# A change to a kernel

A Trainium2 kernel in raw Bass. Each change is traced through the code before it is run; then its result is given, and at the end why.

## The inputs

From the reference program:

~~~python
kernel_name = 'mk_gnn_preln_d4_gnn_r32_7aa908'
~~~

The reference program's inputs, by name, type and shape:

~~~text
x: float32 [1024, 128]
src: int32 [16384]
dst: int32 [16384]
edge_weight: float32 [16384]
L0_gnn_Wm1: float32 [256, 256]
L0_gnn_bm1: float32 [256]
L0_gnn_Wm2: float32 [256, 256]
L0_gnn_bm2: float32 [256]
L0_gnn_Wn1: float32 [512, 512]
L0_gnn_bn1: float32 [512]
L0_gnn_Wn2: float32 [512, 128]
L0_gnn_bn2: float32 [128]
L1_gnn_W0: float32 [128, 128]
L1_gnn_a_src0: float32 [4, 32]
L1_gnn_a_dst0: float32 [4, 32]
L1_gnn_b0: float32 [128]
L1_gnn_W1: float32 [128, 128]
L1_gnn_a_src1: float32 [4, 32]
L1_gnn_a_dst1: float32 [4, 32]
L1_gnn_b1: float32 [128]
L1_gnn_W2: float32 [128, 128]
L1_gnn_a_src2: float32 [4, 32]
L1_gnn_a_dst2: float32 [4, 32]
L1_gnn_b2: float32 [128]
L1_gnn_ln0_g: float32 [128]
L1_gnn_ln0_b: float32 [128]
L1_gnn_ln1_g: float32 [128]
L1_gnn_ln1_b: float32 [128]
L2_gnn_W: float32 [128, 128]
L2_gnn_b: float32 [128]
L3_gnn_W1: float32 [128, 128]
L3_gnn_b1: float32 [128]
L3_gnn_W2: float32 [128, 128]
L3_gnn_b2: float32 [128]
~~~

## The kernel

This version passes the check below. Parts that the changes do not touch are left out, as marked.

~~~python
from contextlib import ExitStack
import concourse.bass as bass
from concourse import mybir
from concourse.alu_op_type import AluOpType as ALU
P = 128
N, E, D = 1024, 16384, 128
NB = N // P
T = E // P
F2 = 2 * D
PAIR = 2 * P
NPAIR = E // PAIR + NB
NCH = 2 * NPAIR
NASK = NPAIR + 2
HEADS, C = 4, 32
CAP = 10
LN_EPS = 1e-5
SLOPE = 0.2
FRAC = 1.0 / 1024.0
FAR = -1e30
BANK = 512
fp32, bf16, fp16 = mybir.dt.float32, mybir.dt.bfloat16, mybir.dt.float16
i32, u32, i16 = mybir.dt.int32, mybir.dt.uint32, mybir.dt.int16
# ... lines 23 to 26 left out
        self.eng, self.sem, self.count, self.base = eng, sem, 0, 0
# ... lines 28 to 31 left out
def gnn_kernel(nc, I, out):
    ctx = ExitStack()
    with ctx:
        sems = {}
        def S(name):
            if name not in sems:
                sems[name] = ctx.enter_context(nc.semaphore(name))
            return sems[name]
        def sb(name, shape, dt=fp32):
            return ctx.enter_context(nc.sbuf_tensor(name, shape, dt))
        PS = ctx.enter_context(nc.psum_tensor("PS", [P, 8 * BANK], fp32))
        def bank(k, n=1):
# ... lines 44 to 50 stand in the diff
        notbefb = sb("notbefb", [P, P], bf16)
        ones = sb("ones", [P, P])
        onesb = sb("onesb", [P, P], bf16)
        x = sb("x", [P, NB, D])
        srci = sb("srci", [P, T], i32)
# ... lines 56 to 63 stand in the diff
        bm2r = sb("bm2r", [1, F2])
        h = sb("h", [P, NB, D + 1])
        hn = sb("hn", [P, NB, D])
        hnT = sb("hnT", [P, N])
        ssq = sb("ssq", [P, NB])
        nrm = sb("nrm", [P, NB])
        Ur = sb("Ur", [P, NB, D + 1])
        hT = sb("hT", [P, N])
        bst = sb("bst", [P, NB, 6])
        bmv = sb("bmv", [P, NB, 2])
        ve = sb("ve", [P, NB])
        sd = sb("sd", [P, NB])
        rstd = sb("rstd", [P, NB])
        rt = sb("rt", [P, NB])
        BT = sb("BT", [P, NB, N])
        bflat = BT[:].rearrange("p b n -> p (b n)")
        PQ = bflat[:, NB * N // 2:NB * N].rearrange("p (b t f) -> p b t f", b=NB, t=2)
# ... lines 81 to 89 stand in the diff
        pb = sb("pb", [P, NB])
        off = sb("off", [P, NB])
        pos = sb("pos", [P, T])
        posi = sb("posi", [P, T], i32)
        loi = sb("loi", [P, T], i32)
# ... lines 95 to 103 stand in the diff
        sew0 = sb("sew0", [P, NCH])
        sewv = sb("sewv", [P, NCH])
        sewb = sb("sewb", [P, NCH], bf16)
        ssrc = sb("ssrc", [P, NCH], i32)
# ... lines 108 to 110 left out
        srcl = sb("srcl", [P, NCH])
        dstf = sb("dstf", [P, NCH])
        valid = sb("valid", [P, NCH])
        rngp = sb("rngp", [P, 2, NCH])
        rngm = sb("rngm", [P, 2, NCH])
        rngf = sb("rngf", [P, 2, NPAIR])
        rngi = sb("rngi", [P, NPAIR], i32)
# ... lines 118 to 148 stand in the diff
        Acols = sb("Acols", [P, 3, 2 * HEADS])
# ... lines 150 to 176 stand in the diff
        b31 = sb("b31", [P, 1])
        b32 = sb("b32", [P, D])
        HP = msum[:].rearrange("p i n -> p (i n)").bitcast(bf16)[:, 0:3 * NB * (D + 1)]\
# ... lines 180 to 182 left out
        zT = TT[0]
        block = ctx.enter_context(nc.Block())
        @block.sync
        def _(eng):
            eng.dma_start(x[:], I["x"].rearrange("(b p) f -> p b f", p=P)).then_inc(S("x_loaded"), 16)
            eng.dma_start(srci[:], I["src"].rearrange("(p t) -> p t", t=T)).then_inc(S("edges_loaded"), 16)
            eng.dma_start(dsti[:], I["dst"].rearrange("(p t) -> p t", t=T)).then_inc(S("edges_loaded"), 16)
            eng.dma_start(ew, I["edge_weight"].rearrange("(p t) -> p t", t=T)).then_inc(S("edges_loaded"), 16)
            eng.dma_start(Wm1[:], I["L0_gnn_Wm1"].rearrange("(k p) n -> p k n", p=P)).then_inc(S("wm_loaded"), 16)
            eng.dma_start(Wm2[:], I["L0_gnn_Wm2"].rearrange("(k p) n -> p k n", p=P)).then_inc(S("wm_loaded"), 16)
            eng.dma_start(bm1[:], I["L0_gnn_bm1"].partition_broadcast(P)).then_inc(S("wm_loaded"), 16)
            eng.dma_start(bm2[:], I["L0_gnn_bm2"].rearrange("(a n) -> a n", a=1)).then_inc(S("wm_loaded"), 16)
            for l in range(3):
                eng.dma_start(Wg[:, l, :], I[f"L1_gnn_W{l}"]).then_inc(S("wg_loaded"), 16)
                for i, a in enumerate(("src", "dst")):
                    eng.dma_start(acol[:, l, i:i + 1], I[f"L1_gnn_a_{a}{l}"].rearrange("h (c o) -> (h c) o", o=1))\
# ... lines 199 to 206 stand in the diff
            eng.dma_start(Qtab.rearrange("(b p) f -> p b f", p=P), PQ[:, :, 1, :]).then_inc(S("tables_stored"), 16)
            eng.wait_ge(S("tables_stored"), 32)
            eng.dma_start(Wn2[:], I["L0_gnn_Wn2"].rearrange("(k p) n -> p k n", p=P)).then_inc(S("wn_loaded"), 16)
            for k in range(4):
                eng.dma_start(bn1[:, k:k + 1], I["L0_gnn_bn1"][k * P:(k + 1) * P].rearrange("(p o) -> p o", o=1))\
                   .then_inc(S("wn_loaded"), 16)
            eng.dma_start(bn2[:], I["L0_gnn_bn2"].partition_broadcast(P)).then_inc(S("wn_loaded"), 16)
            eng.dma_start(b2[:], I["L2_gnn_b"].partition_broadcast(P)).then_inc(S("w3_loaded"), 16)
            eng.dma_start(W3[:, 0, :], I["L3_gnn_W1"]).then_inc(S("w3_loaded"), 16)
            eng.dma_start(W3[:, 1, :], I["L3_gnn_W2"]).then_inc(S("w3_loaded"), 16)
            eng.dma_start(b31[:], I["L3_gnn_b1"].rearrange("(p o) -> p o", o=1)).then_inc(S("w3_loaded"), 16)
            eng.dma_start(b32[:], I["L3_gnn_b2"].partition_broadcast(P)).then_inc(S("w3_loaded"), 16)
            eng.wait_ge(S("gathers_over"), 1)
            eng.wait_ge(S("kept_out"), NB)
            eng.dma_start(Wn1, I["L0_gnn_Wn1"].rearrange("(k p) n -> p k n", p=P)).then_inc(S("wn_loaded"), 16)
# ... lines 222 to 225 left out
        def _(eng):
# ... lines 227 to 255 left out
            g.partition_all_reduce(rngm[:].rearrange("p a c -> p (a c)"), rngp[:].rearrange("p a c -> p (a c)"),
                                   P, bass.bass_isa.ReduceOp.max).then_inc(S("spans_reduced"), 1)
# ... lines 258 to 265 left out
                eng.wait_ge(S("slot0_landed"), 64 * i + 64)
                g.sem_inc(S("gathered"), 1)
            eng.wait_ge(S("slot1_landed"), 64 * rounds)
# ... lines 269 to 274 stand in the diff
            def layernorm(k):
                eng.wait_ge(S(f"{k}_var"), 1)
                a.activation(sd[:], ve[:], ACT.Sqrt).then_inc(S(f"{k}_sd"), 1)
            layernorm("ln0")
# ... lines 279 to 284 left out
            a.activation(hT[:], bank(0, 2), ACT.Copy).then_inc(S("ln0_hT"), 1)
# ... lines 286 to 290 left out
            for b in range(NB):
                a.activation(hn[:, b, :], h[:, b, 0:D], ACT.Copy, scale=nrm[:, b:b + 1]).then_inc(S("hn_ready"), 1)
            eng.wait_ge(S("hn_Tp"), 1)
            a.activation(hnT[:], bank(0, 2), ACT.Copy).then_inc(S("hnT_ready"), 1)
            for b in range(NB):
                eng.wait_ge(S("sim_done"), b + 1)
                a.activation(Esim[:, b, :], bank(2 + b % 2), ACT.Exp).then_inc(S("esim_ready"), 1)
            for b in range(NB):
                eng.wait_ge(S("u_done"), b + 1)
                a.activation(Ur[:, b, :], bank(b % 2)[:, 0:D + 1], ACT.Copy).then_inc(S("u_ready"), 1)
            eng.wait_ge(S("WgT_done"), 1)
            a.activation(WgT[:].rearrange("p l f -> p (l f)"), bank(4), ACT.Copy).then_inc(S("WgT_ready"), 1)
            a.activation(Wx[:, :, 0:D], Wg[:, 0:3, :], ACT.Copy).then_inc(S("Wx_ready"), 1)
# ... lines 304 to 309 left out
            a.activation(m1T[:].rearrange("p k e -> p (k e)"), bank(6), ACT.Relu).then_inc(S("m1_ready"), 1)
            def scaled_onehots(g):
# ... lines 312 to 315 left out
                a.activation(OHs32[:], OHs[:], ACT.Copy).then_inc(S("scaled_ready"), 1)
            with eng.Fori(0, NB) as b:
                g0 = eng.value_load(tabs[0:1, bass.ds(b, 1)], min_val=0, max_val=NPAIR - 2)
                end = eng.value_load(tabs[0:1, bass.ds(b + NB, 1)], min_val=1, max_val=NPAIR - 1)
                with eng.Fori(g0, end) as g:
# ... lines 321 to 324 left out
                    a.activation(m2s[:].rearrange("p k e -> p (k e)"), bank(7), ACT.Relu).then_inc(S("m2_ready"), 1)
                    eng.wait_ge(S("t_done"), g + 2)
                    a.activation(m1T[:].rearrange("p k e -> p (k e)"), bank(6), ACT.Relu).then_inc(S("m1_ready"), 1)
# ... lines 328 to 330 left out
                a.activation(msum[:, :, bass.ds(b * P, P)], bank(4)[:, 0:F2].rearrange("p (f n) -> p f n", f=2),
                             ACT.Copy)\
                    .then_inc(S("msum_out"), 1)
            for b in range(NB):
                eng.wait_ge(S("SKT_done"), b + 1)
                a.activation(SKT[:, :, b * P:(b + 1) * P],
                             bank(6 + b % 2).bitcast(bf16).rearrange("p (j n) -> p j n", j=NB), ACT.Copy,
                             scale=1.0 / FRAC).then_inc(S("SKT_ready"), 1)
# ... lines 339 to 344 stand in the diff
                a.activation(n1T[:, m, half * BANK:(half + 1) * BANK], bank(6 + i % 2), ACT.Relu, bias=bn1[:, m:m + 1])\
                    .then_inc(S("n1_ready"), 1)
# ... lines 347 to 385 stand in the diff
            transposed("ln5")
            eng.wait_ge(S("w3_loaded"), 80)
            for half in range(2):
                eng.wait_ge(S("z_done"), half + 1)
                a.activation(zT[:, half * BANK:(half + 1) * BANK], bank(6 + half), ACT.Relu, bias=b31[:])\
                    .then_inc(S("z_ready"), 1)
        @block.vector
        def _(eng):
            v = nc.vector
            link = Chain(eng, S("vector_chain"))
            def link_all(send):
                for b in range(NB):
                    last = send(b)
                link(last)
            def layernorm(k, src, dst, relu=True):
                link_all(lambda b: v.bn_stats(bst[:, b, :], src[:, b, :]))
                link_all(lambda b: v.bn_aggr(bmv[:, b, :], bst[:, b, :]))
                v.tensor_scalar(ve[:], bmv[:, :, 1], LN_EPS, None, ALU.add).then_inc(S(f"{k}_var"), 1)
                eng.wait_ge(S(f"{k}_sd"), 1)
                link(v.reciprocal(rstd[:], sd[:]))
                link(v.tensor_tensor(rt[:], rstd[:], rstd[:], ALU.mult))
                link(v.tensor_tensor(rt[:], rt[:], ve[:], ALU.mult))
                link(v.tensor_scalar(rt[:], rt[:], -0.5, 1.5, ALU.mult, ALU.add))
                link(v.tensor_tensor(rstd[:], rstd[:], rt[:], ALU.mult))
                link_all(lambda b: v.tensor_scalar(dst[:, b, 0:D], src[:, b, :], bmv[:, b, 0:1], rstd[:, b:b + 1],
# ... lines 411 to 416 stand in the diff
            link(v.memset(bm2p[:], 0.0))
            link(v.memset(h[:, :, D:D + 1], 1.0))
            eng.wait_ge(S("x_loaded"), 16)
            layernorm("ln0", x, h)
# ... lines 421 to 423 left out
            link_all(lambda b: v.tensor_scalar(H[:, b, :], blkf[:], float(b), None, ALU.is_equal))
# ... lines 425 to 434 left out
            v.tensor_copy(identb[:], ident[:]).then_inc(S("consts"), 1)
# ... lines 436 to 449 left out
            v.reciprocal(nrm[:], nrm[:]).then_inc(S("norms_inverted"), 1)
            eng.wait_ge(S("wg_loaded"), 16 * 17)
# ... lines 452 to 483 left out
            for t in range(T):
                u = t % RING
                if t >= RING:
                    eng.wait_ge(S("sort_free"), t - RING + 1)
# ... lines 488 to 491 left out
            eng.wait_ge(S("sort_free"), T)
# ... lines 493 to 495 left out
            v.tensor_scalar(sdst, paired(skey), N - 1, None, ALU.bitwise_and).then_inc(S("indices_ready"), 1)
            v.tensor_scalar(gsrc, paired(ssrc), 0, None, ALU.max).then_inc(S("indices_ready"), 1)
            v.tensor_copy(sewv[:], bank(5)[:, NCH:2 * NCH]).then_inc(S("sort_read"), 1)
# ... lines 499 to 505 left out
            v.tensor_tensor(rngp[:, 0, :], sew0[:], valid[:], ALU.mult).then_inc(S("spans_masked"), 1)
# ... lines 507 to 523 left out
            v.tensor_tensor(MS[:], G[:, 0, 0, :, :], G[:, 0, 1, :, :], ALU.add).then_inc(S("msg_ready"), 1)
# ... lines 525 to 550 left out
            v.tensor_tensor(MS[:], G[:, 1, 0, :, :], G[:, 1, 1, :, :], ALU.add).then_inc(S("msg_ready"), 1)
            with eng.Fori(0, NB) as b:
                g0 = eng.value_load(tabs[0:1, bass.ds(b, 1)], min_val=0, max_val=NPAIR - 2)
                end = eng.value_load(tabs[0:1, bass.ds(b + NB, 1)], min_val=1, max_val=NPAIR - 1)
                with eng.Fori(g0, end) as g:
# ... lines 556 to 571 left out
                    for k in range(2):
                        last = v.tensor_scalar(OHs[:, k, :], iotaN[:, 0:P], srcl[:, bass.ds(2 * g + 2 + k, 1)], None,
                                               ALU.is_equal)
                    last.then_inc(S("src_onehots"), 1)
                    eng.wait_ge(S("counts_added"), g + 2)
# ... lines 577 to 588 stand in the diff
            link(v.tensor_scalar(rden[:], rden[:], -1.0, None, ALU.mult))
            eng.wait_ge(S("SKT_done"), 1)
# ... lines 591 to 596 stand in the diff
            every = lambda ap: ap.unsqueeze(1).to_broadcast([P, NB, D])
            nodes = lambda k: bank(k, 2).rearrange("p (b f) -> p b f", f=D)
# ... lines 599 to 667 stand in the diff
                link(v.tensor_copy(HP[:, k, :, :], h[:] if k == 0 else Ur[:]))
                if k < 2:
                    link(v.tensor_tensor(Ur[:], h[:] if k == 0 else Ur[:], HP[:, k, :, :], ALU.subtract))
            v.tensor_copy(rank[:], rden[:, 0:2]).then_inc(S("HP_ready"), 1)
            eng.wait_ge(S("mean_done"), 1)
            link_all(lambda b: v.tensor_copy(cnt[:, b:b + 1],
                                             bank(4 + b // 3)[:, b % 3 * EXT + D:b % 3 * EXT + D + 1]))
            link(v.tensor_scalar(none[:], cnt[:], 1.0, -1.0, ALU.min, ALU.mult))
# ... lines 676 to 691 left out
            v.tensor_tensor(hT[:], hT[:], bank(4, 2), ALU.add).then_inc(S("wsum_ready"), 1)
# ... lines 693 to 696 left out
        def _(eng):
            t = nc.tensor
            def transpose_nodes(src, banks):
                for b in range(NB):
                    last = t.transpose(PS[:, banks * BANK + b * P:banks * BANK + (b + 1) * P], src[:, b, 0:D], ident[:])
                return last
# ... lines 703 to 705 left out
            t.matmul(bank(6)[:, NB:2 * NB], ones[:], tot[:], start=True, stop=True).then_inc(S("prefixed"), 1)
# ... lines 707 to 710 left out
            for b in range(NB):
                if b >= 2:
                    eng.wait_ge(S("PQ_ready"), b - 1)
                to = bank(2 + b % 2)
                t.matmul(to[:, 0:F2], hT[:, b * P:(b + 1) * P], Wm1[:, 0, :], start=True, stop=True)
                t.matmul(to[:, F2:2 * F2], hT[:, b * P:(b + 1) * P], Wm1[:, 1, :], start=True, stop=False)
                t.matmul(to[:, F2:2 * F2], ones[0:1, :], bm1[0:1, :], start=False, stop=True).then_inc(S("PQ_done"), 1)
# ... lines 718 to 723 left out
            def matched(b):
# ... lines 725 to 727 left out
                for i, m in enumerate(others):
                    col = b % (NB // 2) * P
# ... lines 730 to 732 left out
            for i in range(T):
                eng.wait_ge(S("sort_onehots"), i + 1)
                t.matmul(bank(5)[:, 0:2 * NCH], OHlo[:, i % RING, :], KV[:, i % RING, :, :].rearrange("p k c -> p (k c)"),
                         start=(i == 0), stop=(i == T - 1)).then_inc(S("sort_free"), 1)
# ... lines 737 to 748 left out
                if i == 96:
                    eng.wait_ge(S("wg_loaded"), 16 * 17)
# ... lines 751 to 772 left out
            def second_layer(k):
                to = bank(7)[:, k * F2:(k + 1) * F2]
# ... lines 775 to 789 left out
            with eng.Fori(0, NB) as b:
# ... lines 791 to 825 left out
                eng.wait_ge(S("counts_out"), b + 1)
# ... lines 827 to 843 left out
            for i in range(8):
                m, half = divmod(i, 2)
                if i >= 2:
                    eng.wait_ge(S("n1_ready"), i - 1)
                for c in range(4):
                    src = hT[:] if c == 0 else catT[c - 1]
                    last = t.matmul(bank(6 + i % 2), Wn1[:, c, m * P:(m + 1) * P], src[:, half * BANK:(half + 1) * BANK],
# ... lines 851 to 853 left out
            for b in range(NB):
                for m in range(4):
# ... lines 856 to 933 stand in the diff
                    for k in range(3):
                        w = D + 1 if k == 0 else D
                        last = t.matmul(bank(4 + b // 3)[:, b % 3 * EXT:b % 3 * EXT + w],
# ... lines 937 to 940 left out
            transpose_nodes(Y, 0).then_inc(S("agg_Tp"), 1)
# ... lines 942 to 982 left out
~~~

## The check

Each version is built for the chip and then run in the instruction-level simulator with its race detector on. The run must end, and the outputs must be finite and agree with the reference within bounds. A version can fail by a data race, a semaphore race, a deadlock, NaN or inf, wrong values, a read of memory that it has not written, or a refusal by the build. The simulator fills memory that was never written with NaN and refuses most reads of bytes that still belong to an earlier tile. The race detector takes semaphore waits and drains, with what follows from them, as order. Queue order serves between TensorE's matmuls and transposes, except in the row-tile case below; on another engine it does not order a compute instruction's write after an earlier compute instruction's read, whatever the distance. It also counts as data races, when nothing orders them, two engines on one PSUM bank and 32-partition quadrant, reads included; two matmuls from different row tiles of one tiling mode into one bank and quadrant; and two Pool instructions in which different Q7 cores both read or both write the same 16 partitions, the cores being counted from each operand's start partition. A wait on an engine's compute instruction covers its earlier compute instructions. Most reads of SBUF or PSUM bytes last written under another tensor's name are refused, padding included.

## Change 1, to the kernel above

~~~diff
--- before.py
+++ after.py
@@ -44,7 +44,8 @@
             return PS[:, k * BANK:(k + n) * BANK]
         pid = sb("pid", [P, 1])
         iota = sb("iota", [P, NCH])
-        iotaN = sb("iotaN", [P, N], fp16)
+        early = sb("early", [P, 2, 2 * F2])
+        iotaN = early[:, 0, :].bitcast(fp16)
         ident = sb("ident", [P, P])
         before = sb("before", [P, P])
         beforeb = sb("beforeb", [P, P], bf16)
@@ -56,8 +57,8 @@
         dsti = sb("dsti", [P, T], i32)
         carried = sb("carried", [P, 2, T])
         key, ew = carried[:, 0, :], carried[:, 1, :]
-        Wm1 = sb("Wm1", [P, 2, F2])
-        Wm2 = sb("Wm2", [P, 2, F2])
+        Wm = sb("Wm", [P, 2, 2, F2])
+        Wm1, Wm2 = Wm[:, 0, :, :], Wm[:, 1, :, :]
         bm1 = sb("bm1", [P, F2])
         bm2 = sb("bm2", [1, F2])
         bm2p = sb("bm2p", [P, F2], bf16)
@@ -81,9 +82,12 @@
         Esim = bflat[:, 0:NB * N // 2].rearrange("p (b n) -> p b n", b=NB)
         blki = sb("blki", [P, T], i32)
         blkf = sb("blkf", [P, T])
-        H = sb("H", [P, NB, T])
-        cs = sb("cs", [P, NB, T])
-        onesT = sb("onesT", [P, NB * T], bf16)
+        CT = sb("CT", [P, NB, N])
+        cflat = CT[:].rearrange("p b n -> p (b n)")
+        H = cflat[:, 0:N].rearrange("p (b t) -> p b t", b=NB)
+        cs = cflat[:, N:2 * N].rearrange("p (b t) -> p b t", b=NB)
+        onesT = cflat[:, 2 * N:2 * N + N // 2].bitcast(bf16)
+        CThigh = CT[:].bitcast(bf16).rearrange("p b (n t) -> p b n t", t=2)[:, :, :, 1]
         tot = sb("tot", [P, NB])
         npf = sb("npf", [P, NB])
         npi = sb("npi", [P, NB], i32)
@@ -95,9 +99,10 @@
         lo = sb("lo", [P, T])
         hi = sb("hi", [P, T])
         RING = 4
-        m2s = sb("m2s", [P, 2, F2])
+        late = sb("late", [P, 2, 2 * F2])
+        m2s = late[:, 0, :].rearrange("p (k f) -> p k f", k=2)
         OHlo = m2s[:].rearrange("p k f -> p (k f)").rearrange("p (r n) -> p r n", r=RING)
-        KV = sb("KV", [P, RING, 2, NCH])
+        KV = cflat[:, 3 * N:3 * N + RING * 2 * NCH].rearrange("p (r k c) -> p r k c", r=RING, k=2)
         tabs = sb("tabs", [P, 2 * NB + 1], i32)
         skey = sb("skey", [P, NCH], i32)
         sew = sb("sew", [P, 3, NCH])
@@ -118,31 +123,32 @@
         nfrom = sb("nfrom", [P, NPAIR])
         stg = sb("stg", [P, 2, 4], u32)
         G = sb("G", [P, 2, 2, 2, F2])
-        MS = sb("MS", [P, 2, F2])
-        m1T = sb("m1T", [P, 4, P])
-        OHs = sb("OHs", [P, 2, P], bf16)
-        OHs32 = sb("OHs32", [P, 2, P])
+        edge = sb("edge", [P, 2, 2 * F2])
+        MS = edge[:, 0, :].rearrange("p (k f) -> p k f", k=2)
+        m1T = edge[:, 1, :].rearrange("p (k e) -> p k e", k=4)
+        hots = sb("hots", [P, N], bf16)
+        OHs = hots[:, 0:PAIR].rearrange("p (k n) -> p k n", k=2)
+        OHe = hots[:, PAIR:N].rearrange("p (k j n) -> p k j n", k=2, j=3)
+        scratch = sb("scratch", [P, 2, PAIR])
+        OHs32, prod = (scratch[:, i, :].rearrange("p (k n) -> p k n", k=2) for i in range(2))
         OHc = sb("OHc", [P, 2, P], fp16)
-        OHe = sb("OHe", [P, 2, 3, P], bf16)
         OHd = sb("OHd", [P, 2, N + P], bf16)
-        prod = sb("prod", [P, 2, P])
         rank = sb("rank", [P, 2])
         keepv = sb("keepv", [P, 2])
         msum = sb("msum", [P, 2, N])
-        CT = sb("CT", [P, NB, N], i16)
         sqj = sb("sqj", [P, D])
         cntf = sb("cntf", [P, N])
         zeros = hn[:].rearrange("p b f -> p (b f)").bitcast(bf16)
         Ptab = nc.dram_tensor("Ptab", [N, F2], fp32, kind="Internal").ap()
         Qtab = nc.dram_tensor("Qtab", [N, F2], fp32, kind="Internal").ap()
         Wn1 = G[:].rearrange("p s t k f -> p (s t k f)").rearrange("p (k n) -> p k n", k=4)
-        Wn2 = sb("Wn2", [P, 4, D])
+        Wn2 = late[:, 1, :].rearrange("p (k n) -> p k n", k=4)
         bn1 = sb("bn1", [P, 4])
         bn2 = sb("bn2", [P, D])
         catT = [msum[:, 0, :], msum[:, 1, :], hnT[:]]
         n1T = sb("n1T", [P, 4, N])
         SK = n1T[:].rearrange("p m n -> p (m n)").bitcast(bf16).rearrange("p (b n) -> p b n", b=NB)
-        Wg = sb("Wg", [P, 4, D])
+        Wg = early[:, 1, :].rearrange("p (k n) -> p k n", k=4)
         WgT = sb("WgT", [P, 4, D])
         acol = sb("acol", [P, 3, 2])
         headm = sb("headm", [P, HEADS])
@@ -150,27 +156,36 @@
         EXT = D + 2 * HEADS
         Wx = sb("Wx", [P, 3, EXT])
         bg = sb("bg", [P, 3, D])
-        lng = sb("lng", [P, 2, D])
-        lnb = sb("lnb", [P, 2, D])
+        lng = sb("lng", [P, 2])
+        lnb = sb("lnb", [P, 2])
         identb = sb("identb", [P, P], bf16)
         HX = sb("HX", [P, NB, HEADS, C + 1])
         AL = sb("AL", [P, NB, 2 * HEADS])
         Sx = sb("Sx", [P, NB, HEADS])
-        zl = sb("zl", [P, NB, HEADS])
-        lz = sb("lz", [P, NB, HEADS])
         Aall = sb("Aall", [P, NB, HEADS])
-        Ball = sb("Ball", [P, NB, HEADS])
+        nmr = sb("nmr", [P, NB])
+        s2n = sb("s2n", [P, NB, HEADS])
         s8 = sb("s8", [P, NB, HEADS])
         s2 = sb("s2", [P, NB, HEADS])
         rden = sb("rden", [P, NB])
         mask = n1T[:].rearrange("p m n -> p (m n)").bitcast(bf16).rearrange("p (b n) -> p b n", b=NB)
         SKT = sb("SKT", [P, NB, N], bf16)
-        TT = [H[:].rearrange("p b t -> p (b t)"), cs[:].rearrange("p b t -> p (b t)")]
-        Eb = [cntf[:], hnT[:]]
-        EC = [G[:, i, :, :, :].rearrange("p t k f -> p (t k f)") for i in range(2)]
-        Brow = msum
-        junk = [OHd[:, i, 0:N] for i in range(2)]
-        OT = KV[:].rearrange("p r k c -> p (r k c)")[0:C + 1, 0:N]
+        RINGS = 3
+        TT = [early[:].rearrange("p i f -> p (i f)"), late[:].rearrange("p i f -> p (i f)"),
+              Ur[:].rearrange("p b f -> p (b f)")[:, 0:N]]
+        Eb = [cntf[:], hnT[:], Wm[:].rearrange("p w k f -> p (w k f)")]
+        EC = [G[:, i, :, :, :].rearrange("p t k f -> p (t k f)") for i in range(2)]\
+            + [edge[:].rearrange("p i f -> p (i f)")]
+        Crow = msum
+        junk = [hots[:], scratch[:].rearrange("p i f -> p (i f)").bitcast(bf16)]
+        UNITS = HEADS * NB
+        Srow = lambda hd: 0 if hd == 0 else 6
+        Arow = lambda hd: 2 + 2 * (hd % 2)
+        on_dve = lambda n: n >= UNITS - NB and n % 2 == 1
+        POOLED = sum(not on_dve(n) for n in range(UNITS))
+        pooled = lambda n: sum(not on_dve(m) for m in range(n))
+        held = lambda n: n - pooled(n)
+        OT = OHd[:].rearrange("p k n -> p (k n)").bitcast(fp32)[0:C + 1, 0:N]
         Y = hn
         b2 = sb("b2", [P, D])
         W3 = sb("W3", [P, 2, D])
@@ -199,8 +214,10 @@
                        .then_inc(S("wg_loaded"), 16)
                 eng.dma_start(bg[:, l, :], I[f"L1_gnn_b{l}"].partition_broadcast(P)).then_inc(S("wg_loaded"), 16)
             for l in range(2):
-                eng.dma_start(lng[:, l, :], I[f"L1_gnn_ln{l}_g"].partition_broadcast(P)).then_inc(S("wg_loaded"), 16)
-                eng.dma_start(lnb[:, l, :], I[f"L1_gnn_ln{l}_b"].partition_broadcast(P)).then_inc(S("wg_loaded"), 16)
+                eng.dma_start(lng[:, l:l + 1], I[f"L1_gnn_ln{l}_g"].rearrange("(p o) -> p o", o=1))\
+                   .then_inc(S("wg_loaded"), 16)
+                eng.dma_start(lnb[:, l:l + 1], I[f"L1_gnn_ln{l}_b"].rearrange("(p o) -> p o", o=1))\
+                   .then_inc(S("wg_loaded"), 16)
             eng.dma_start(Wg[:, 3, :], I["L2_gnn_W"]).then_inc(S("wg_loaded"), 16)
             eng.wait_ge(S("PQ_ready"), NB)
             eng.dma_start(Ptab.rearrange("(b p) f -> p b f", p=P), PQ[:, :, 0, :]).then_inc(S("tables_stored"), 16)
@@ -269,6 +286,15 @@
             g.sem_inc(S("gathered"), 1)
             eng.wait_ge(S("slot0_landed"), 64 * rounds)
             g.sem_inc(S("gathers_over"), 1)
+            for l in range(3):
+                for n in range(UNITS):
+                    if on_dve(n):
+                        continue
+                    eng.wait_ge(S("gat_exp"), POOLED * l + pooled(n) + 1)
+                    if n >= RINGS:
+                        eng.wait_ge(S("gat_pv"), UNITS * l + n - RINGS + 1)
+                    g.tensor_tensor(EC[n % RINGS], Eb[pooled(n) % RINGS], CT[:, n % NB, :], ALU.mult)\
+                     .then_inc(S("gat_ec"), 1)
         @block.scalar
         def _(eng):
             a = nc.scalar
@@ -339,6 +365,7 @@
             eng.wait_ge(S("catT_done"), 1)
             a.activation(catT[2], bank(4, 2), ACT.Copy).then_inc(S("catT_ready"), 1)
             eng.wait_ge(S("wn_loaded"), 16 * 7)
+            eng.wait_ge(S("loops_added"), 1)
             for i in range(8):
                 m, half = divmod(i, 2)
                 eng.wait_ge(S("n1_done"), i + 1)
@@ -347,39 +374,64 @@
             def transposed(k):
                 eng.wait_ge(S(f"{k}_Tp"), 1)
                 a.activation(hT[:], bank(0, 2), ACT.Copy).then_inc(S(f"{k}_hT"), 1)
+            def to_gat(k, gain, shift):
+                eng.wait_ge(S(f"{k}_scaled"), 1)
+                for b in range(NB // 2, NB):
+                    a.activation(h[:, b, 0:D], (x if k == "ln1" else Y)[:, b, :], ACT.Identity, bias=nmr[:, b:b + 1],
+                                 scale=rstd[:, b:b + 1]).then_inc(S("normed_act"), 1)
+                for half in range(2):
+                    eng.wait_ge(S(f"{k}_Tp"), half + 1)
+                    a.activation(hT[:, half * BANK:(half + 1) * BANK], bank(half), ACT.Relu, bias=shift, scale=gain)\
+                        .then_inc(S(f"{k}_hT"), 1)
             layernorm("ln1")
-            transposed("ln1")
+            to_gat("ln1", 1.0, 0.0)
             for l in range(3):
-                k = f"g{l}"
+                def distances(hd):
+                    eng.wait_ge(S("gat_rowD_done"), HEADS * l + hd + 1)
+                    a.activation(Crow[:, hd % 2, :], bank(Arow(hd), 2), ACT.Copy, scale=SLOPE - 1.0)\
+                        .then_inc(S("gat_rowC"), 1)
+                distances(0)
                 eng.wait_ge(S("gat_ext_done"), l + 1)
                 for i, nb in enumerate((3, 3, 2)):
                     ext = bank(4 + i)[:, 0:nb * EXT].rearrange("p (b c) -> p b c", c=EXT)
+                    a.activation(AL[:, 3 * i:3 * i + nb, :], ext[:, :, D:EXT], ACT.Copy)
                     a.activation(HX[:, 3 * i:3 * i + nb, :, 0:C], ext[:, :, 0:D].rearrange("p b (h c) -> p b h c", c=C),
-                                 ACT.Copy)
-                    a.activation(AL[:, 3 * i:3 * i + nb, :], ext[:, :, D:EXT], ACT.Copy).then_inc(S("gat_ext"), 1)
+                                 ACT.Copy).then_inc(S("gat_ext"), 1)
+                distances(1)
                 def sums_out(hd):
-                    eng.wait_ge(S("gat_pv"), HEADS * NB * l + NB * (hd + 1))
                     if hd:
                         eng.wait_ge(S("sumsT"), HEADS * l + hd)
-                    a.activation(OT, bank(6, 2)[0:C + 1, :], ACT.Copy).then_inc(S("sums"), 1)
-                for hd in range(HEADS):
-                    if hd >= 2:
-                        eng.wait_ge(S("gat_tt"), HEADS * NB * l + NB * (hd - 1))
-                    eng.wait_ge(S("gat_rowB_done"), HEADS * l + hd + 1)
-                    a.activation(Brow[:, hd % 2, :], bank(4, 2), ACT.Copy).then_inc(S("gat_rowB"), 1)
-                    for j in range(NB):
-                        n = NB * hd + j
-                        if hd and j == 1:
-                            sums_out(hd - 1)
-                        eng.wait_ge(S("gat_tt"), HEADS * NB * l + n + 1)
-                        if n >= 2:
-                            eng.wait_ge(S("gat_ec"), HEADS * NB * l + n - 1)
-                        a.activation(Eb[n % 2], TT[n % 2], ACT.Exp, bias=s2[:, j, hd:hd + 1])\
-                            .then_inc(S("gat_exp"), 1)
+                    eng.wait_ge(S("gat_pv_half"), HEADS * l + hd + 1)
+                    a.activation(OT[:, 0:BANK], bank(0)[0:C + 1, :], ACT.Copy).then_inc(S("sums"), 1)
+                    eng.wait_ge(S("gat_pv"), UNITS * l + NB * (hd + 1))
+                    a.activation(OT[:, BANK:N], bank(1)[0:C + 1, :], ACT.Copy).then_inc(S("sums"), 1)
+                def exponentials(n):
+                    eng.wait_ge(S("gat_bounded"), POOLED * l + pooled(n) + 1)
+                    a.activation(Eb[pooled(n) % RINGS], Eb[pooled(n) % RINGS], ACT.Exp, bias=1.0, scale=-1.0)\
+                        .then_inc(S("gat_exp"), 1)
+                for n in range(UNITS):
+                    hd, j = divmod(n, NB)
+                    eng.wait_ge(S("gat_tt"), UNITS * l + n + 1)
+                    if on_dve(n):
+                        if held(n):
+                            eng.wait_ge(S("gat_ec_dve"), (UNITS - POOLED) * l + held(n))
+                        a.activation(bank(6, 2), TT[n % RINGS], ACT.Exp, bias=s2[:, j, hd:hd + 1])\
+                            .then_inc(S("gat_exp_dve"), 1)
+                    else:
+                        if pooled(n) >= RINGS:
+                            eng.wait_ge(S("gat_ec"), POOLED * l + pooled(n) - RINGS + 1)
+                        a.activation(Eb[pooled(n) % RINGS], TT[n % RINGS], ACT.Relu, bias=s2n[:, j, hd:hd + 1], scale=-1.0)\
+                            .then_inc(S("gat_bounded"), 1)
+                    if n and not on_dve(n - 1):
+                        exponentials(n - 1)
+                    if hd and j == 3:
+                        sums_out(hd - 1)
+                    if hd and j == 4 and hd + 1 < HEADS:
+                        distances(hd + 1)
                 sums_out(HEADS - 1)
                 if l < 2:
                     layernorm(f"ln{l + 2}")
-                    transposed(f"ln{l + 2}")
+                    to_gat(f"ln{l + 2}", lng[:, l:l + 1], lnb[:, l:l + 1])
             layernorm("ln4")
             transposed("agg")
             layernorm("ln5")
@@ -411,6 +463,20 @@
                                                    ALU.subtract, ALU.mult))
                 if relu:
                     v.tensor_scalar(dst[:, :, 0:D], dst[:, :, 0:D], 0.0, None, ALU.max).then_inc(S(f"{k}_h"), 1)
+            def to_gat(k, src):
+                link_all(lambda b: v.bn_aggr(bmv[:, b, :], bst[:, b, :]))
+                v.tensor_scalar(ve[:], bmv[:, :, 1], LN_EPS, None, ALU.add).then_inc(S(f"{k}_var"), 1)
+                eng.wait_ge(S(f"{k}_sd"), 1)
+                link(v.reciprocal(rstd[:], sd[:]))
+                link(v.tensor_tensor(rt[:], rstd[:], rstd[:], ALU.mult))
+                link(v.tensor_tensor(rt[:], rt[:], ve[:], ALU.mult))
+                link(v.tensor_scalar(rt[:], rt[:], -0.5, 1.5, ALU.mult, ALU.add))
+                link(v.tensor_tensor(rstd[:], rstd[:], rt[:], ALU.mult))
+                v.scalar_tensor_tensor(nmr[:], bmv[:, :, 0], -1.0, rstd[:], ALU.mult, ALU.mult)\
+                    .then_inc(S(f"{k}_scaled"), 1)
+                for b in range(NB // 2):
+                    v.tensor_scalar(h[:, b, 0:D], src[:, b, :], bmv[:, b, 0:1], rstd[:, b:b + 1],
+                                    ALU.subtract, ALU.mult).then_inc(S("normed_dve"), 1)
             link(v.memset(ones[:], 1.0))
             link(v.memset(onesb[:], 1.0))
             link(v.memset(onesT[:], 1.0))
@@ -577,12 +643,13 @@
                     for k in range(2):
                         v.tensor_scalar(OHd[:, k, 0:N], iotaN[:], dstf[:, bass.ds(2 * g + 2 + k, 1)], None, ALU.is_equal)
                 eng.wait_ge(S("pair_done"), end + 1)
-                v.tensor_copy(cntf[:], bank(0, 2)).then_inc(S("counts_out"), 1)
+                ct = CT[:, bass.ds(b, 1), :].rearrange("p o n -> p (o n)")
+                whole = cntf[:, 0:N // 2].bitcast(i16)
+                v.tensor_scalar(ct, bank(0, 2), 1.0, None, ALU.mult).then_inc(S("counts_out"), 1)
                 eng.wait_ge(S("counts_out"), b + 1)
-                ct = CT[:, bass.ds(b, 1), :].rearrange("p o n -> p (o n)")
-                v.tensor_copy(ct, cntf[:]).then_inc(S("ct_out"), 1)
+                v.tensor_scalar(whole, ct, 1.0, None, ALU.mult).then_inc(S("ct_out"), 1)
                 eng.wait_ge(S("ct_out"), b + 1)
-                v.tensor_tensor(SK[:, bass.ds(b, 1), :].rearrange("p o n -> p (o n)"), cntf[:], ct, ALU.subtract)\
+                v.tensor_tensor(SK[:, bass.ds(b, 1), :].rearrange("p o n -> p (o n)"), ct, whole, ALU.subtract)\
                     .then_inc(S("kept_out"), 1)
                 eng.wait_ge(S("kept_out"), b + 1)
             link(v.reciprocal(rden[:], Ur[:, :, D]))
@@ -591,6 +658,7 @@
             for b in range(NB):
                 v.scalar_tensor_tensor(hn[:, b, :], Ur[:, b, 0:D], rden[:, b:b + 1], h[:, b, 0:D], ALU.mult, ALU.add)\
                     .then_inc(S("u_final"), 1)
+            link_all(lambda b: v.tensor_tensor(CT[:, b, :], CT[:, b, :], SK[:, b, :], ALU.subtract))
             link_all(lambda b: v.tensor_tensor(CT[:, b, b * P:(b + 1) * P], CT[:, b, b * P:(b + 1) * P], ident[:],
                                                ALU.add))
             v.tensor_copy(rank[:], rden[:, 0:2]).then_inc(S("loops_added"), 1)
@@ -599,69 +667,80 @@
             eng.wait_ge(S("n2_done"), 1)
             link(v.tensor_tensor(Ur[:, :, 0:D], nodes(0), every(bn2[:]), ALU.add))
             link(v.scalar_tensor_tensor(x[:], Ur[:, :, 0:D], 0.0, x[:], ALU.max, ALU.add))
-            layernorm("ln1", x, h)
+            link_all(lambda b: v.bn_stats(bst[:, b, :], x[:, b, :]))
+            to_gat("ln1", x)
             for i in range(NB):
                 eng.wait_ge(S("maskT_done"), i + 1)
-                v.tensor_scalar(mask[:, i, :], bank(2 * (i % 2)).bitcast(i16), 0.5, FAR, ALU.is_lt, ALU.mult)\
+                v.tensor_scalar(mask[:, i, :], bank(2 + i % 2).bitcast(i16), 0.5, FAR, ALU.is_lt, ALU.mult)\
                     .then_inc(S("mask_ready"), 1)
             eng.wait_ge(S("mask_ready"), NB)
             for l in range(3):
-                k = f"g{l}"
-                for hd in range(HEADS):
+                def maxima(hd, blocks):
                     eng.wait_ge(S("gat_rowS_done"), HEADS * l + hd + 1)
-                    for i in range(NB):
+                    for i in blocks:
                         n = NB * hd + i
                         if n >= 2:
-                            eng.wait_ge(S("gat_smax"), HEADS * NB * l + n - 1)
-                        v.tensor_tensor_reduce(junk[n % 2], bank(2 * (hd % 2), 2), mask[:, i, :], 1.0, 2 * FAR,
+                            eng.wait_ge(S("gat_smax"), UNITS * l + n - 1)
+                        v.tensor_tensor_reduce(junk[n % 2], bank(Srow(hd), 2), mask[:, i, :], 1.0, 2 * FAR,
                                                ALU.add, ALU.max, Sx[:, i, hd:hd + 1]).then_inc(S("gat_smax"), 1)
-                eng.wait_ge(S("gat_smax"), HEADS * NB * l + NB * HEADS)
+                def columns(hd):
+                    eng.wait_ge(S("gat_smax"), UNITS * l + NB * (hd + 1))
+                    dcol = AL[:, :, HEADS + hd]
+                    d8, below = (bank(Srow(hd))[:, i * NB:(i + 1) * NB] for i in range(2))
+                    link(v.tensor_scalar(d8, dcol, 1.0 - SLOPE, None, ALU.mult))
+                    link(v.scalar_tensor_tensor(below, Sx[:, :, hd], -SLOPE, d8, ALU.mult, ALU.add))
+                    v.scalar_tensor_tensor(Aall[:, :, hd], Sx[:, :, hd], -1.0, below, ALU.mult, ALU.min)                        .then_inc(S("cols_ready"), 1)
+                def divide(hd, half):
+                    o = bank(Arow(hd) + (half.start * 2 // NB))[:, 0:NB * (C + 1)].rearrange("p (b c) -> p b c", c=C + 1)[:, half, :]
+                    link(v.reciprocal(rden[:, half], o[:, :, C]))
+                    return v.tensor_tensor(Y[:, half, hd * C:(hd + 1) * C], o[:, :, 0:C],
+                                           rden[:, half].unsqueeze(2).to_broadcast([P, half.stop - half.start, C]),
+                                           ALU.mult)
+                maxima(0, range(NB))
                 eng.wait_ge(S("gat_ext"), 3 * l + 3)
-                dcol = AL[:, :, HEADS:2 * HEADS]
-                link(v.tensor_tensor(zl[:], dcol, Sx[:], ALU.add))
-                link(v.scalar_tensor_tensor(lz[:], zl[:], SLOPE, zl[:], ALU.mult, ALU.max))
-                link(v.tensor_tensor(Aall[:], dcol, lz[:], ALU.subtract))
-                link(v.scalar_tensor_tensor(Ball[:], dcol, SLOPE, lz[:], ALU.mult, ALU.subtract))
                 link(v.tensor_scalar(s8[:], AL[:, :, 0:HEADS], 1.0 - SLOPE, None, ALU.mult))
-                v.tensor_scalar(s2[:], AL[:, :, 0:HEADS], SLOPE, None, ALU.mult).then_inc(S("cols_ready"), 1)
-                eng.wait_ge(S("cols_ready"), l + 1)
-                def weighted(n):
-                    eng.wait_ge(S("gat_exp"), HEADS * NB * l + n + 1)
-                    if n >= 2:
-                        eng.wait_ge(S("gat_pv"), HEADS * NB * l + n - 1)
-                    v.scalar_tensor_tensor(EC[n % 2], Eb[n % 2], 2.0, CT[:, n % NB, :], ALU.min, ALU.mult)\
-                        .then_inc(S("gat_ec"), 1)
-                def divide(hd):
-                    eng.wait_ge(S("sumsT"), HEADS * l + hd + 1)
-                    o = bank(4)[:, 0:NB * (C + 1)].rearrange("p (b c) -> p b c", c=C + 1)
-                    link(v.reciprocal(rden[:], o[:, :, C]))
-                    v.tensor_tensor(Y[:, :, hd * C:(hd + 1) * C], o[:, :, 0:C],
-                                    rden[:].unsqueeze(2).to_broadcast([P, NB, C]), ALU.mult)\
-                        .then_inc(S("head_divided"), 1)
-                    eng.wait_ge(S("head_divided"), HEADS * l + hd + 1)
-                for n in range(NB * HEADS):
+                link(v.tensor_scalar(s2[:], AL[:, :, 0:HEADS], SLOPE, None, ALU.mult))
+                link(v.tensor_scalar(s2n[:], AL[:, :, 0:HEADS], -SLOPE, 1.0, ALU.mult, ALU.add))
+                columns(0)
+                for n in range(UNITS):
                     hd, j = divmod(n, NB)
                     if j == 0:
                         eng.wait_ge(S("gat_rowA_done"), HEADS * l + hd + 1)
-                        eng.wait_ge(S("gat_rowB"), HEADS * l + hd + 1)
-                    if n >= 2:
-                        eng.wait_ge(S("gat_exp"), HEADS * NB * l + n - 1)
-                    v.scalar_tensor_tensor(TT[n % 2], bank(2 * (hd % 2), 2), s8[:, j, hd:hd + 1], Brow[:, hd % 2, :],
-                                           ALU.add, ALU.max).then_inc(S("gat_tt"), 1)
-                    if n:
-                        weighted(n - 1)
-                    if j == 3 and hd:
-                        divide(hd - 1)
-                weighted(NB * HEADS - 1)
-                divide(HEADS - 1)
-                link(v.tensor_tensor(Y[:], Y[:], every(bg[:, l, :]), ALU.add))
+                        eng.wait_ge(S("gat_rowC"), HEADS * l + hd + 1)
+                    if n >= RINGS and on_dve(n - RINGS):
+                        eng.wait_ge(S("gat_exp_dve"), (UNITS - POOLED) * l + held(n - RINGS) + 1)
+                    elif n >= RINGS:
+                        eng.wait_ge(S("gat_bounded"), POOLED * l + pooled(n - RINGS) + 1)
+                    v.scalar_tensor_tensor(TT[n % RINGS], Crow[:, hd % 2, :], s8[:, j, hd:hd + 1], bank(Arow(hd), 2),
+                                           ALU.max, ALU.add).then_inc(S("gat_tt"), 1)
+                    if hd + 1 < HEADS and j < 6:
+                        maxima(hd + 1, ((0,), (1, 2), (3,), (4, 5), (6,), (7,))[j])
+                        if j == 5:
+                            columns(hd + 1)
+                    if on_dve(n - 1):
+                        eng.wait_ge(S("gat_exp_dve"), (UNITS - POOLED) * l + held(n))
+                        eng.wait_ge(S("gat_pv"), UNITS * l + n - RINGS)
+                        v.scalar_tensor_tensor(EC[(n - 1) % RINGS], bank(6, 2), 2.0, CT[:, (n - 1) % NB, :],
+                                               ALU.min, ALU.mult).then_inc(S("gat_ec_dve"), 1)
+                    if hd and j == 3:
+                        eng.wait_ge(S("sumsT"), HEADS * l + hd)
+                        divide(hd - 1, slice(0, NB)).then_inc(S("head_divided"), 1)
+                eng.wait_ge(S("gat_exp_dve"), (UNITS - POOLED) * (l + 1))
+                eng.wait_ge(S("gat_pv"), UNITS * l + UNITS - RINGS)
+                v.scalar_tensor_tensor(EC[(UNITS - 1) % RINGS], bank(6, 2), 2.0, CT[:, NB - 1, :],
+                                       ALU.min, ALU.mult).then_inc(S("gat_ec_dve"), 1)
+                for i in range(2):
+                    half = slice(i * NB // 2, (i + 1) * NB // 2)
+                    eng.wait_ge(S("last_sumsT"), 2 * l + i + 1)
+                    link(divide(HEADS - 1, half))
+                    if l == 2:
+                        link(v.tensor_tensor(x[:, half, :], x[:, half, :], Y[:, half, :], ALU.add))
+                    else:
+                        for b in range(half.start, half.stop):
+                            last = v.bn_stats(bst[:, b, :], Y[:, b, :])
+                        link(last)
                 if l < 2:
-                    layernorm(f"ln{l + 2}", Y, h, relu=False)
-                    hf = h[:, :, 0:D]
-                    link(v.tensor_tensor(hf, hf, every(lng[:, l, :]), ALU.mult))
-                    link(v.tensor_tensor(hf, hf, every(lnb[:, l, :]), ALU.add))
-                    v.tensor_scalar(hf, hf, 0.0, None, ALU.max).then_inc(S(f"ln{l + 2}_h"), 1)
-            link(v.tensor_tensor(x[:], x[:], Y[:], ALU.add))
+                    to_gat(f"ln{l + 2}", Y)
             layernorm("ln4", x, h)
             eng.wait_ge(S("ln4_h"), 1)
             for k in range(3):
@@ -856,78 +935,96 @@
                     last = t.matmul(PS[:, b * P:(b + 1) * P], n1T[:, m, b * P:(b + 1) * P], Wn2[:, m, :],
                                     start=(m == 0), stop=(m == 3))
             last.then_inc(S("n2_done"), 1)
-            eng.wait_ge(S("ln1_h"), 1)
-            transpose_nodes(h, 0).then_inc(S("ln1_Tp"), 1)
-            eng.wait_ge(S("ln1_hT"), 1)
+            def normed(k, turn):
+                for half in range(2):
+                    for i in range(NB // 2):
+                        b = half * NB // 2 + i
+                        eng.wait_ge(S("normed_act" if half else "normed_dve"), turn * NB // 2 + i + 1)
+                        last = t.transpose(PS[:, b * P:(b + 1) * P], h[:, b, 0:D], ident[:])
+                    last.then_inc(S(f"{k}_Tp"), 1)
+            normed("ln1", 0)
             eng.wait_ge(S("loops_added"), 1)
             for i in range(NB):
                 if i >= 2:
                     eng.wait_ge(S("mask_ready"), i - 1)
                 for j in range(NB):
-                    last = t.transpose(bank(2 * (i % 2)).bitcast(bf16)[:, j * P:(j + 1) * P],
-                                       CT[:, j, i * P:(i + 1) * P].bitcast(bf16), identb[:])
+                    last = t.transpose(bank(2 + i % 2).bitcast(bf16)[:, j * P:(j + 1) * P],
+                                       CThigh[:, j, i * P:(i + 1) * P], identb[:])
                 last.then_inc(S("maskT_done"), 1)
             eng.wait_ge(S("mask_ready"), NB)
             eng.wait_ge(S("Wx_ready"), 2)
             for l in range(3):
-                k = f"g{l}"
+                k = f"ln{l + 1}"
                 if l:
-                    eng.wait_ge(S(f"ln{l + 1}_h"), 1)
-                    transpose_nodes(h, 0).then_inc(S(f"ln{l + 1}_Tp"), 1)
-                    eng.wait_ge(S(f"ln{l + 1}_hT"), 1)
-                for b in range(NB):
-                    last = t.matmul(bank(4 + b // 3)[:, b % 3 * EXT:(b % 3 + 1) * EXT], hT[:, b * P:(b + 1) * P],
-                                    Wx[:, l, :], start=True, stop=True)
-                last.then_inc(S("gat_ext_done"), 1)
-                for hd in range(HEADS):
-                    if hd >= 2:
-                        eng.wait_ge(S("gat_smax"), HEADS * NB * l + NB * (hd - 1))
-                    for half in range(2):
-                        last = t.matmul(bank(2 * (hd % 2) + half),
-                                        Wx[:, l, D + hd:D + hd + 1].to_broadcast([P, P]),
-                                        hT[:, half * BANK:(half + 1) * BANK], start=True, stop=True)
-                    last.then_inc(S("gat_rowS_done"), 1)
-                eng.wait_ge(S("cols_ready"), l + 1)
-                eng.wait_ge(S("gat_ext"), 3 * l + 3)
+                    normed(k, l)
+                def row(to, col, half):
+                    return t.matmul(bank(to + half), Wx[:, l, D + col:D + col + 1].to_broadcast([P, P]),
+                                    hT[:, half * BANK:(half + 1) * BANK], start=True, stop=True)
+                def sources(hd):
+                    row(Srow(hd), hd, 0)
+                    row(Srow(hd), hd, 1).then_inc(S("gat_rowS_done"), 1)
+                def distances(hd):
+                    row(Arow(hd), HEADS + hd, 0)
+                    row(Arow(hd), HEADS + hd, 1).then_inc(S("gat_rowD_done"), 1)
                 def rows(hd):
-                    if hd:
-                        eng.wait_ge(S("gat_rowB"), HEADS * l + hd)
-                    if hd >= 2:
-                        eng.wait_ge(S("gat_tt"), HEADS * NB * l + NB * (hd - 1))
+                    eng.wait_ge(S("cols_ready"), HEADS * l + hd + 1)
+                    eng.wait_ge(S("gat_rowC"), HEADS * l + hd + 1)
                     for b in range(NB):
-                        last = t.matmul(PS[:, 4 * BANK + b * P:4 * BANK + (b + 1) * P],
-                                        Ball[:, b, hd:hd + 1].to_broadcast([P, P]), ident[:], start=True, stop=True)
-                    last.then_inc(S("gat_rowB_done"), 1)
-                    for b in range(NB):
-                        to = 2 * (hd % 2) * BANK + b * P
+                        to = Arow(hd) * BANK + b * P
                         last = t.matmul(PS[:, to:to + P], Aall[:, b, hd:hd + 1].to_broadcast([P, P]), ident[:],
                                         start=True, stop=True)
                     last.then_inc(S("gat_rowA_done"), 1)
-                def sums_transposed(hd):
-                    eng.wait_ge(S("sums"), HEADS * l + hd + 1)
-                    eng.wait_ge(S("gat_rowB"), HEADS * l + min(hd + 2, HEADS))
-                    for i in range(NB):
-                        last = t.transpose(bank(4)[:, i * (C + 1):(i + 1) * (C + 1)], OT[:, i * P:(i + 1) * P],
+                def sums_transposed(hd, half):
+                    to = bank(Arow(hd) + (half if hd == HEADS - 1 else 0))
+                    for i in range(half * NB // 2, (half + 1) * NB // 2):
+                        last = t.transpose(to[:, i * (C + 1):(i + 1) * (C + 1)], OT[:, i * P:(i + 1) * P],
                                            ident[0:C + 1, 0:C + 1])
-                    last.then_inc(S("sumsT"), 1)
+                    return last
+                eng.wait_ge(S(f"{k}_hT"), 1)
+                row(Srow(0), 0, 0)
+                eng.wait_ge(S(f"{k}_hT"), 2)
+                row(Srow(0), 0, 1).then_inc(S("gat_rowS_done"), 1)
+                distances(0)
+                for b in range(NB):
+                    to = bank(4 + b // 3)[:, b % 3 * EXT:(b % 3 + 1) * EXT]
+                    t.matmul(to, hT[:, b * P:(b + 1) * P], Wx[:, l, :], start=True, stop=False)
+                    last = t.matmul(to[:, 0:D], ones[0:1, :], bg[0:1, l, :], start=False, stop=True)
+                last.then_inc(S("gat_ext_done"), 1)
+                eng.wait_ge(S("gat_ext"), 3 * l + 3)
+                distances(1)
+                sources(1)
                 rows(0)
-                rows(1)
-                for n in range(NB * HEADS):
+                for n in range(UNITS):
                     hd, j = divmod(n, NB)
                     if j == 0 and hd:
-                        eng.wait_ge(S("sums"), HEADS * l + hd)
-                    eng.wait_ge(S("gat_ec"), HEADS * NB * l + n + 1)
+                        eng.wait_ge(S("sums"), 2 * (HEADS * l + hd))
+                    if on_dve(n):
+                        eng.wait_ge(S("gat_ec_dve"), (UNITS - POOLED) * l + held(n) + 1)
+                    else:
+                        eng.wait_ge(S("gat_ec"), POOLED * l + pooled(n) + 1)
                     for half in range(2):
-                        last = t.matmul(bank(6 + half)[0:C + 1, :], HX[:, j, hd, :],
-                                        EC[n % 2][:, half * BANK:(half + 1) * BANK],
+                        last = t.matmul(bank(half)[0:C + 1, :], HX[:, j, hd, :],
+                                        EC[n % RINGS][:, half * BANK:(half + 1) * BANK],
                                         start=(j == 0), stop=(j == NB - 1))
+                        if j == NB - 1 and half == 0:
+                            last.then_inc(S("gat_pv_half"), 1)
                     last.then_inc(S("gat_pv"), 1)
                     if j == 0 and hd:
-                        sums_transposed(hd - 1)
-                    if j == 3 and hd and hd + 1 < HEADS:
-                        eng.wait_ge(S("head_divided"), HEADS * l + hd)
+                        eng.wait_ge(S("gat_tt"), UNITS * l + NB * hd)
+                        sums_transposed(hd - 1, 0)
+                        sums_transposed(hd - 1, 1).then_inc(S("sumsT"), 1)
+                    if j == 1 and hd and hd + 1 < HEADS:
+                        eng.wait_ge(S("head_divided"), (HEADS - 1) * l + hd)
+                        distances(hd + 1)
+                    if j == 2 and hd + 1 < HEADS:
                         rows(hd + 1)
-                sums_transposed(HEADS - 1)
+                        if hd + 2 < HEADS:
+                            sources(hd + 2)
+                eng.wait_ge(S("sums"), 2 * HEADS * l + 2 * HEADS - 1)
+                eng.wait_ge(S("gat_tt"), UNITS * l + UNITS)
+                sums_transposed(HEADS - 1, 0).then_inc(S("last_sumsT"), 1)
+                eng.wait_ge(S("sums"), 2 * HEADS * l + 2 * HEADS)
+                sums_transposed(HEADS - 1, 1).then_inc(S("last_sumsT"), 1)
             eng.wait_ge(S("HP_ready"), 1)
             for b in range(NB):
                 for j in range(NB):
~~~

### Trace

1. The diff, hunk by hunk.
 - Tensors: `early` holds iotaN and Wg; `Wm` holds Wm1 and Wm2; `CT` becomes fp32 and hosts H, cs, onesT and KV; `late` holds m2s and Wn2; `edge` holds MS and m1T; `hots` and `scratch` hold the one-hots and prod.
 - lng and lnb become [P, 2]; nmr and s2n are new; zl, lz and Ball go. TT, Eb and EC become rings of 3; OT moves into OHd, junk into hots and scratch.
 - Sync: lng and lnb load as columns.
 - Pool: a new loop multiplies Eb by CT into EC (gat_exp, gat_pv, gat_ec).
 - ScalarE: a wait on loops_added; `to_gat`; a new GAT loop (gat_rowC, gat_bounded, gat_exp, gat_exp_dve, sums).
 - VectorE: `to_gat`; CT from PSUM in the node loop; CT minus SK; maxima, columns and divide per head (cols_ready, head_divided, gat_ec_dve).
 - TensorE: `normed`, mask transposes into banks 2 and 3, a new GAT schedule (sumsT, last_sumsT, gat_pv_half).

2. Sizes. NPAIR = 64 + 8 = 72 and NCH = 144. In `cflat` (8192 fp32), H takes 0:1024, cs 1024:2048, onesT 2048:2560, KV 3072:4224, with no overlap. `hots` has 256 + 768 = 1024 bf16. CT grows by 16 KiB; folding H, cs, onesT and KV returns 14848 bytes, and lng with lnb returns 2032 more. Total space falls slightly, so space closes.

3. Does CT overwrite KV or H while they are still read? The first CT write follows `eng.wait_ge(S("pair_done"), end + 1)`, a TensorE increment later on that queue than the KV matmuls. That closes KV. TT[0] takes over Wg; whether lines 942 to 982 still read Wg[:, 3, :] is not printed, so nothing is concluded there.

4. Node loop. `v.tensor_scalar(ct, bank(0, 2), ...)` increments counts_out, waited for at b+1; `whole` increments ct_out, waited for; SK increments kept_out, waited for before the next trip. Later `CT - SK` leaves integers. SK shares n1T, and the new ScalarE wait on loops_added holds back the n1T writes until that subtraction has finished. loops_added needs no n1 result, so this wait makes no cycle.

5. Mask. CThigh is the upper bf16 half of an fp32 count: 1.0 gives 0x3F80, positive as i16, and 0 gives 0. The comparison with 0.5 works. The transposes write unit-step 128-column runs, which the Trainium skill's PSUM page allows for 2-byte transposes.

6. Algebra. A = min(0.8d - 0.2S, -S) equals d - leaky(d + S). TT = max(-0.8d, 0.8s) + A equals the old maximum. exp(1 - relu(1 - TT - s2)) caps the exponent at 1, and true edges lie at or below 0. The bias bg is added into HX, whose weights normalise to 1. In `columns`, each VectorE instruction has one PSUM input. Values close.

7. Layer norm waits. normed_dve and normed_act each gain 4 per turn, and `turn * NB // 2 + i + 1` asks for 1..4, 5..8, 9..12. They match. wg_loaded stays at 17 transfers.

8. Layer l = 0, heads. on_dve holds for n = 25, 27, 29, 31, so POOLED = 28. TensorE at n=2 waits for cols_ready 2, which VectorE reaches at n=5; TT 5 needs only gat_bounded 3, which ScalarE supplies without gat_ec. At n=8 TensorE waits for sums 2. ScalarE's `sums_out(0)` comes at n=11 and needs gat_pv 8, already reached. TensorE then transposes head 0 and sumsT becomes 1. VectorE at n=11 waits for sumsT 1, divides, and head_divided becomes 1. TensorE at n=9 goes on to distances(2). No cycle here.

9. Banks in l = 0. Bank 2 takes sumsT of head 0 after gat_tt 8, so TT has finished reading it. Banks 6 and 7 are rewritten by sources(2) after cols_ready 2. The exponentials into bank(6, 2) begin at n=25, after columns(3) at n=21. Order holds.

10. Counting per layer: does each semaphore gain what its formula assumes?
 - gat_pv: 32 per layer, formula UNITS * l. Agrees.
 - sums: two per `sums_out`, four heads, 8; formula 2 * (HEADS * l + hd). Agrees.
 - cols_ready, gat_rowC, gat_rowD_done, gat_rowS_done, gat_rowA_done: 4 each. Agree.
 - head_divided: only `if hd and j == 3`, so 3; TensorE waits `(HEADS - 1) * l + hd`. Agrees.
 - last_sumsT: 2, waited as 2 * l + i + 1. Agrees.
 - sumsT: the increment is `sums_transposed(hd - 1, 1).then_inc(S("sumsT"), 1)` under `if j == 0 and hd`, so heads 0, 1, 2 only: 3 per layer. Head 3 increments last_sumsT instead.
 The waits on sumsT are `eng.wait_ge(S("sumsT"), HEADS * l + hd)` on VectorE and `HEADS * l + hd` in `sums_out` on ScalarE, a step of 4 per layer.

11. Layer l = 1, traced. sumsT enters at 3. At n=8 TensorE transposes head 0 and sumsT becomes 4. VectorE at n=11 (hd = 1, j = 3) waits for 4 * 1 + 1 = 5. The fifth increment is TensorE's transpose of head 1 at n=16. Before that, at n=9, TensorE waits for head_divided 3 * 1 + 1 = 4, but the value is 3: the fourth comes from the divide that VectorE has not issued. VectorE waits for TensorE and TensorE for VectorE.

12. Could another increment save it? No printed line outside the head loop raises sumsT, and the unprinted TensorE lines come after the GAT loop, behind the block. ScalarE's `sums_out(1)` in l = 1 also asks for 5, and the transpose of head 1 needs the sums that it would write, a second cycle. The stop does not depend on timing.

13. Weighing. Layer 0 runs through with its accesses ordered on the printed lines. In layer 1 the sumsT waits exceed what is posted by one, and VectorE and TensorE block each other on every schedule. No certain earlier fault was found; the Wg overlay concerns later, unprinted code. The forecast is a deadlock in the second attention layer.

Verdict before the run: it deadlocks (chance of passing: 3 in 100).

### Result

The version deadlocked.

~~~text
DeadlockException: Deadlock detected!
simulate(): machine quiescent with 24 timeline(s) still parked — deadlock:
  Core 0: DVE waits for PE, PE waits for DVE.
  The program has branches, so an instruction said to be still to come may never run.
  Core 0: DVE is stuck at I-2495 (Reciprocal, kernel.py:695): sumsT (Sem179) is 4 and must be >= 5. PE I-4186 (Matmult, kernel.py:980) would add 1, but comes 35 instructions after I-4142, where PE is stuck; 4 more instructions would add to it.
  Core 0: PE is stuck at I-4142 (Matmult, kernel.py:961): head_divided (Sem229) is 3 and must be >= 4. DVE I-2497 (TensorTensor, kernel.py:696) would add 1, but comes 1 instruction after I-2495, where DVE is stuck; 5 more instructions would add to it.
  Core 0: AC
~~~

## Trying a fix

Steps 10 and 11 found this fault: DVE's `sumsT` is 4 and needs 5, and PE's `head_divided` is 3 and needs 4. Both waits on `sumsT`, on VectorE and in ScalarE's `sums_out`, need the step `HEADS - 1`, three increments per layer. The message is cut at "AC".

~~~diff
--- before.py
+++ after.py
@@ -401,5 +401,5 @@
                 def sums_out(hd):
                     if hd:
-                        eng.wait_ge(S("sumsT"), HEADS * l + hd)
+                        eng.wait_ge(S("sumsT"), (HEADS - 1) * l + hd)
                     eng.wait_ge(S("gat_pv_half"), HEADS * l + hd + 1)
                     a.activation(OT[:, 0:BANK], bank(0)[0:C + 1, :], ACT.Copy).then_inc(S("sums"), 1)
@@ -724,5 +724,5 @@
                                                ALU.min, ALU.mult).then_inc(S("gat_ec_dve"), 1)
                     if hd and j == 3:
-                        eng.wait_ge(S("sumsT"), HEADS * l + hd)
+                        eng.wait_ge(S("sumsT"), (HEADS - 1) * l + hd)
                         divide(hd - 1, slice(0, NB)).then_inc(S("head_divided"), 1)
                 eng.wait_ge(S("gat_exp_dve"), (UNITS - POOLED) * (l + 1))
~~~

With `(HEADS - 1) * l + hd` the waits ask for 1 to 3, 4 to 6 and 7 to 9, exactly what TensorE posts for heads 0 to 2. Head 3 keeps `last_sumsT`. The other printed counts agree, and layer 0 is unchanged. No tensor grows. The risk is a fault behind the deadlock: `TT[0]` overwrites `Wg`, whose block 3 the left-out last lines might still read. That uncertainty leaves a pass likely but not sure. Chance of passing: 80 in 100.

The patched version passed the check.

The run confirms that the two thresholds cure the fault: the waits now ask for posts that TensorE makes, and nothing is given up, for no wait was removed and the rings, the Pool multiply and the per-head schedule stay. It does not test either hunk alone, and the patched version was not run on a chip. The printed lines have no third wait on `sumsT` to mend. The forecast's doubt about `Wg` was a guess at left-out lines.

## Why change 1 failed

The rule comes from the code: a cumulative threshold must step by what one layer posts. Before the change `sums_transposed` ran for all four heads under the one name `sumsT`, so the multiplier `HEADS` was right. The new name for the last head left it one too large. A chip would hang too (not run): the Trainium skill's page on debugging hangs names unsatisfiable semaphore waits as a cause.

The trace in hindsight. The forecast was right. Step 10 decided it by counting posts per layer against each formula, and step 11 traced the stop. Recounted, the other thresholds and the sizes hold: NCH 144, KV 3072 to 4224, POOLED 28. Two clauses are inexact, without effect on the forecast. Step 12 says that the unprinted TensorE lines come after the GAT loop, but several groups of them, such as lines 791 to 825, come before it; that they raise no `sumsT` is shown by the message's value 4, which is 3 from layer 0 plus 1. Step 6 gives each instruction of `columns` one PSUM input, but the first, which reads `dcol` from AL, has none, so at most one is right. The result shows that layer 0 gets through. Step 3's doubt about Wg under TT[0] rested on left-out lines; the failing run stopped before them, and the patched version passed the check. Step 12's second cycle, through ScalarE's `sums_out(1)`, follows from the code, but this run stops before it: ScalarE has passed `sums_out(0)` at n=11 and at n=12 waits for a `gat_tt` that VectorE, held at n=11, has not posted.

To carry over. When a change moves one trip's increment of a cumulative semaphore to a new name, recount the posts per outer loop and compare them with the multiplier in every wait on the old name, tracing the second outer trip, since the first agrees.
